# A change to a kernel

A Trainium2 kernel in raw Bass. Each change is traced through the code before it is run; then its result is given, and at the end why.

## The inputs

From the reference program:

~~~python
kernel_name = 'mk_sandwich_d2_jaxref_r8_11ab31'
~~~

The reference program's inputs, by name, type and shape:

~~~text
L0_attn_resid: float32 [1, 1024, 512]
L0_attn_Wq: float32 [512, 512]
L0_attn_Wk: float32 [512, 128]
L0_attn_Wv: float32 [512, 128]
L0_attn_Wo: float32 [512, 512]
L0_ffn_qweight_gu: uint32 [64, 2752]
L0_ffn_qzeros_gu: uint32 [4, 344]
L0_ffn_scales_gu: float32 [4, 2752]
L0_ffn_g_idx_gu: int32 [512]
L0_ffn_qweight_down: uint32 [172, 512]
L0_ffn_qzeros_down: uint32 [10, 64]
L0_ffn_scales_down: float32 [10, 512]
L0_ffn_g_idx_down: int32 [1376]
L1_attn_w_q: float32 [512, 4096]
L1_attn_w_k: float32 [512, 1024]
L1_attn_w_v: float32 [512, 1024]
L1_attn_w_o: float32 [4096, 512]
L1_ffn_W_base: float32 [512, 512]
L1_ffn_b_base: float32 [512]
L1_ffn_W_router: float32 [8, 512]
L1_ffn_lora_A: float32 [8, 16, 512]
L1_ffn_lora_B: float32 [8, 512, 16]
~~~

## The kernel

This version passes the check below. Parts that the changes do not touch are left out, as marked.

~~~python
from contextlib import ExitStack, contextmanager
import concourse.bass as bass
import concourse.mybir as mybir
F32 = mybir.dt.float32
F32R = mybir.dt.float32r
I32 = mybir.dt.int32
U32 = mybir.dt.uint32
ALU = mybir.AluOpType
ACT = mybir.ActivationFunctionType
AX = mybir.AxisListType
P = 128
T = 1024
D = 512
KT = D // P
TB = T // P
HALF = 512
# ... lines 17 to 19 left out
KV = 8
GH = HEADS // KV
# ... lines 22 to 26 left out
DN_GROUPS = INTER // 128
FT = -(-INTER // P)
# ... lines 29 to 32 left out
class Core:
    def __init__(self, nc, ctx):
        self.nc, self.own = nc, []
        self.banks = [ctx.enter_context(nc.psum_tensor(f"bank{i}", [P, HALF], F32)) for i in range(4)]
        self.slots = [ctx.enter_context(nc.psum_tensor(f"slot{i}", [P, 2 * HALF], F32)) for i in range(2)]
# ... lines 38 to 43 left out
        before, self.own = self.own, []
# ... lines 45 to 49 left out
def constants(core, tensors, ident_d, mask_d):
    nc = core.nc
    ident, mask, eps, ones = tensors
# ... lines 53 to 65 left out
def seam(core, name, consts, acc, xh, xl, x_src, x_dst, residual, last, ahead=(), on_pool=None):
    nc = core.nc
    ident, mask, eps, ones = consts
    src = x_src.rearrange("(b p) d -> p b d", p=P)
    dst = x_dst.rearrange("(b p) d -> p b d", p=P) if x_dst is not None else None
    with core.stage(name) as sb:
# ... lines 72 to 93 left out
        with nc.Block() as block:
# ... lines 95 to 137 left out
            def _(dve):
# ... lines 139 to 171 left out
                for h in range(2):
# ... lines 173 to 175 left out
                    half = slice(h * hb, (h + 1) * hb)
                    dve.scalar_tensor_tensor(shift[:, half], mv[1][:, half, 0], -1.0, rstd[1][:, half],
                                             ALU.mult, ALU.mult).then_inc(shifted, 1)
                for n in range(2 * KT):
                    dve.wait_ge(hi_ready, n + 1)
                    k, h = n % KT, n // KT
                    cols = slice(h * HALF, (h + 1) * HALF)
# ... lines 183 to 197 left out
class Seam:
    RING = 4
    STEPS = TB + 3
    def __init__(self, core, name, consts, x_src, x_dst, out, ready, tiles, turned_to=None, turn_banks=None, keep=None):
        self.ident, _, self.eps, _ = consts
# ... lines 203 to 284 left out
    def vector(self, dve, s):
# ... lines 286 to 293 left out
        if not last and 0 <= b < TB:
            dve.wait_ge(self.hi, b + 1)
            cols = slice(b * P, (b + 1) * P)
# ... lines 297 to 320 left out
def products(pe, out, pairs, start=True, stop=True):
    for n, (w, m) in enumerate(pairs):
        mm = pe.matmul(out, w, m, start=start and n == 0, stop=stop and n == len(pairs) - 1)
    return mm
def three(wh, wl, mh, ml):
    return [(wh, mh), (wh, ml), (wl, mh)]
class Layer0Weights:
    NW = 2 * D + 3 * P
    SW = D + 2 * P
    def __init__(self, raw, cos, sin, io):
        self.raw, self.cos, self.sin = raw, cos, sin
        cols = (("Wq", 0, D), ("Wk", D, D + P), ("Wv", D + P, self.SW))
# ... lines 333 to 341 left out
def project_layer0(core, consts, xh, xl, weights, q_scr, k_scr, v32, k_stack, q_first):
    nc = core.nc
    ident, mask, eps, ones = consts
    raw, cos, sin, NW, SW = weights.raw, weights.cos, weights.sin, weights.NW, weights.SW
    QK = D // P + 1
    with core.stage("p0") as sb:
# ... lines 348 to 368 left out
        with nc.Block() as block:
# ... lines 370 to 418 left out
            def _(dve):
# ... lines 420 to 423 left out
                for n in range(CH):
                    m, h = chunk(n)
                    cols = slice(h * HALF, (h + 1) * HALF)
# ... lines 427 to 439 left out
            def _(pe):
                pe.wait_ge(w_split, 1)
                for h in range(2):
                    cols, vc = slice(h * HALF, (h + 1) * HALF), slice(D + P, SW)
# ... lines 444 to 446 left out
                for b in range(TB):
                    mm = pe.transpose(core.banks[b // 4][:, (b % 4) * P:(b % 4 + 1) * P], vt[:, b * P:(b + 1) * P], ident[:, :])
                mm.then_inc(v_proj, 1)
                pe.wait_ge(w_split, 3)
                for n in range(CH):
                    m, h = chunk(n)
                    cols = slice(h * HALF, (h + 1) * HALF)
                    if n >= 2:
                        pe.wait_ge(prod, 2 * (n - 1))
                    for s, base in ((0, 0), (1, SW)):
                        wc = slice(base + m * P, base + (m + 1) * P)
                        pairs = [pr for k in range(KT)
                                 for pr in three(wh[:, k, wc], wl[:, k, wc], xh[:, k, cols], xl[:, k, cols])]
                        mm = products(pe, core.slots[n % 2][:, s * HALF:(s + 1) * HALF], pairs)
# ... lines 461 to 503 left out
        ready, _, it = min((e for e in able if e[0] <= start + 30), key=lambda e: e[1])
# ... lines 505 to 555 left out
    tiles = [it for it in pe if it[0] == "S"]
# ... lines 557 to 559 left out
    home, after, users, at = [], [], [None] * 4, 0
# ... lines 561 to 572 left out
def attention0(core, consts, v32, k_stack, q_first, q_scr, wo, wo_h, wo_l, ctxn):
    nc = core.nc
    ident, mask, eps, ones = consts
    UNITS, RING, PT, QBUFS = 2 * KV, RING0, PT0, 3
# ... lines 577 to 584 left out
        bank = s_home[n][0]
        return core.slots[bank // 2][:, bank % 2 * HALF + c0:bank % 2 * HALF + c1]
    with core.stage("a0") as sb:
# ... lines 588 to 591 left out
        mm = [sb(f"mm{i}", [P, P]) for i in range(2)]
# ... lines 593 to 606 left out
        sel_done, pv_done = core.sem("a0_sel_done"), core.sem("a0_pv_done")
        ctx_copied, rec_done, norm_done = core.sem("a0_ctx_copied"), core.sem("a0_rec_done"), core.sem("a0_norm_done")
        with nc.Block() as block:
# ... lines 610 to 634 left out
            def _(pool):
                for i in range(1, QBUFS):
                    pool.memset(q_stack[i][:, :, :, :].bitcast(F32), 0.0).then_inc(zeros_set, 1)
                for i in range(2):
                    pool.memset(mm[i][:, :], 0.0).then_inc(mm_zero, 1)
                for it in pool_order:
                    u = it[1]
                    if it == ("P", 4):
# ... lines 643 to 645 left out
                        pool.tensor_tensor(wo_l[:, :, :], wo_raw[:, :, :], wo_h[:, :, :].bitcast(F32), ALU.subtract).then_inc(wo_split, 1)
                    g, h = UNITS0[u]
                    if it[0] == "P":
# ... lines 649 to 653 left out
                        parts = mm[u % 2][:, 0:8 * GH].rearrange("p (s j b) -> p s j b", s=2, b=4)
                        pool.tensor_copy(parts[:, 0, :, :].bitcast(F32R), low[u % (LEAD0 + 1)][:, :, :]).then_inc(m_hi, 1)
                        pool.wait_ge(m_hi, u + 1)
                        pool.tensor_tensor(parts[:, 1, :, :], low[u % (LEAD0 + 1)][:, :, :], parts[:, 0, :, :], ALU.subtract).then_inc(m_ready, 1)
# ... lines 658 to 670 left out
            def _(act):
                for it in act_order:
                    u = it[1]
                    g, h = UNITS0[u]
                    if it[0] == "E":
                        act.wait_ge(pv_done, quad[u, last_kb(u)] + 1)
                        if u >= 2:
                            act.wait_ge(ring_full, ring["C", u - 2] + 1)
                        act.activation(ctx[u % 2][:, :], pv_bank[:, :], ACT.Copy).then_inc(ctx_copied, 1)
                        continue
                    act.wait_ge(ring_full, ring[it] + 1)
                    if it[0] == "M":
                        if u >= 2:
                            act.wait_ge(m_landed[u % 2], 16 * (u // 2))
                        act.activation(mrow[u % 2][:, :], ring_bank(it)[0:8 * GH, 0:P], ACT.Copy).then_inc(ring_free, 1)
                    elif it[0] == "T":
                        kb, j = it[2], it[3]
                        w, n = width0(h, kb), quad[u, kb]
                        if j == 0 and n >= PT:
                            act.wait_ge(pv_done, n - PT + 1)
                        act.activation(pt[n % PT][:, j, 0:w], ring_bank(it)[:, 0:w], ACT.Exp, scale=-1.0).then_inc(ring_free, 1)
                    else:
                        if u >= 2:
                            act.wait_ge(norm_done, u - 1)
                        act.activation(ctxt[u % 2][:, :, :, :].rearrange("p b j i -> p (b j i)"), ring_bank(it)[:, :],
                                       ACT.Copy).then_inc(ring_free, 1)
# ... lines 697 to 714 left out
            def _(pe):
                for it in pe_order:
                    u = it[1]
                    g, h = UNITS0[u]
                    if it[0] == "S":
# ... lines 720 to 723 left out
                        if s_after[n] is not None:
# ... lines 725 to 731 left out
                    if it[0] == "PV":
# ... lines 733 to 742 left out
                        t.then_inc(pv_done, 1)
# ... lines 744 to 746 left out
                    if it[0] == "M":
                        pe.wait_ge(m_ready, u + 1)
                        t = pe.transpose(ring_bank(it)[:, 0:P], mm[u % 2][:, :], ident[:, :])
# ... lines 750 to 756 left out
                                      start=True, stop=True)
                    else:
                        pe.wait_ge(ctx_copied, u + 1)
                        for b in range(4):
                            t = pe.transpose(ring_bank(it)[:, b * P:(b + 1) * P], ctx[u % 2][:, b * P:(b + 1) * P], ident[:, :])
                    t.then_inc(ring_full, 1)
def attention(core, name, layer, consts, acc, xh, xl, io):
    nc = core.nc
    ident, mask, eps, ones = consts
    one = layer == 1
    UNITS = 2 * GH
# ... lines 768 to 785 stand in the diff
    def steps(u, has_next):
        v = u + AHEAD
        out = [[] for _ in range(KBS[u % 2])]
        if v < UNITS or has_next:
            for b, t in zip((3, 2, 1, 0), scores_at(u)):
                out[t].append(("S", v, b))
        j = (u + 3) // 2
        if one and u % 2 and (j < GH or has_next):
            out[3 if u == UNITS - 3 else 2].append(("Q", j))
        if one and u == UNITS - 3 and has_next:
            out[2].append(("K", GH))
# ... lines 797 to 806 stand in the diff
        if not one and u == UNITS + 1:
            for c, t in enumerate((1, 2, 4, 5)):
                out[t].append(("W", 4 + c))
        return out
    def units_of(has_next):
        return range(2, UNITS + 2 if has_next else UNITS)
    def tail(has_next):
        return [] if has_next else ([] if one else [("R", 1)]) + [("W", 4 + c) for c in range(4)]
    def schedule(has_next):
        return [it for u in units_of(has_next) for tile in steps(u, has_next) for it in tile] + tail(has_next)
    start = [("K", 0), ("VT", 0), ("Q", 0), ("V", 0), ("V", 1), ("Q", 1)] if one else []
    start += [("S", u, b) for u in range(AHEAD) for b in (3, 2, 1, 0)]
    first = list(start)
# ... lines 820 to 822 left out
    place_start = {it: n - N0 for n, it in enumerate(start)}
    place_turn = {it: n for n, it in enumerate(schedule(True))}
    place_last = {it: n for n, it in enumerate(schedule(False))}
    HI0 = sum(it[0] in ("K", "Q", "V") for it in start)
    with core.stage(name) as sb:
        probs = [sb(f"probs{i}", [P, 18 * P]) for i in range(NB)]
        pt_h = sb("pt_h", [P, 4, HALF], F32R)
        pt_l = sb("pt_l", [P, 4, HALF], F32R)
# ... lines 831 to 833 left out
        AJ = 2 if one else 1
# ... lines 835 to 839 left out
        if one:
            qh, ql = sb("qh", [P, 2, T], F32R), sb("ql", [P, 2, T], F32R)
            kh, kl = sb("kh", [P, T], F32R), sb("kl", [P, T], F32R)
            vh, vl = sb("vh", [P, TB, P], F32R), sb("vl", [P, TB, P], F32R)
# ... lines 844 to 847 left out
        else:
# ... lines 849 to 851 left out
            v_pad = sb("v_pad", [P, TB, GH, P], F32R)
# ... lines 853 to 858 left out
        tbank, obank = core.banks[0:2], core.banks[2:4]
# ... lines 860 to 868 left out
        slot_free = core.sem(f"{name}_slot_free")
# ... lines 870 to 873 left out
        pt_hi = core.sem(f"{name}_pt_hi")
        pt_lo = core.sem(f"{name}_pt_lo")
        pv_done = core.sem(f"{name}_pv_done")
# ... lines 877 to 881 left out
        OUTS = UNITS if one else 2
# ... lines 883 to 885 left out
                6: [("wo", 2), ("wo", 3)], 7: [("q", GH + 2)]}
        W_TURN = [w for u in W_AT for w in W_AT[u]]
        W_LAST = [w for w in W_TURN if w[0] == "wo" or w[0] == "q" and w[1] < GH]
        NW = len(W_TURN)
        full = lambda g, n: (g + 1) * N + (N0 + n + 1)
        read = lambda g, n: g * N + (N0 + n + 1 + 2)
        vacant = lambda g, n: g * N + (N0 + n + 1)
        slot_of = lambda n: core.slots[(N0 + n) % 2]
        full_before = lambda g, it, first: g * N + max(N0 + place_turn[it] + 1, N + N0 + place_start[first] + 1)
        q_used = lambda g, j: (full(g, place_turn[("Q", j - 2)]) if ("Q", j - 2) in place_turn
                               else full_before(g, ("Q", j + 2), ("Q", j - 2)))
        read_before = lambda g, it, first: g * N + max(N0 + place_turn[it] + 3 - N, N0 + place_start[first] + 3)
# ... lines 898 to 904 stand in the diff
            return t[:, j, :].rearrange("p (a c) -> p a c", a=4)[:, 0:4:3, :]
        def bank_view(t, s):
            return t[:, s, :] if s else t[:, s, :].rearrange("p (a c) -> p a c", a=2)
        def bank_out(u):
            return obank[u % 2][:, :] if u % 2 else obank[u % 2][:, :].rearrange("p (a c) -> p a c", a=2)
        def turns(eng, turn):
            with eng.Fori(0, KV - 1) as g:
                turn(g, place_turn, True)
            turn(KV - 1, place_last, False)
        with nc.Block() as block:
            @block.sync
            def _(sp):
# ... lines 917 to 920 left out
                def load(g, what, j):
                    if what == "kv":
                        sp.wait_ge(kv_split, g + (j + 1))
                        for s, w in enumerate((io["wk"], io["wv"])):
# ... lines 925 to 934 left out
                def turn(g, place, has_next):
# ... lines 936 to 942 left out
                    for j in range(GH) if has_next else ():
                        sp.wait_ge(slot_full, full(g, place[("S", 2 * j + 1, 0)]) if j >= 2
                                   else full_before(g, ("S", 2 * j + 1 + UNITS, 0), ("S", 2 * j + 1, 0)))
# ... lines 946 to 960 left out
            def _(pool):
# ... lines 962 to 964 left out
                def split(raw, hi, lo, count, done):
# ... lines 966 to 968 left out
                    pool.tensor_tensor(lo, raw, hi.bitcast(F32), ALU.subtract).then_inc(done, 1)
                def prepare(g, what, j, count, place):
# ... lines 971 to 975 left out
                    elif what == "q":
                        pool.wait_ge(q_loaded[j % 2], g * 32 + (j // 2) * 16 + 16)
                        if place is place_start and j == 2:
                            pool.wait_ge(slot_full, full(0, place_start[("Q", 0)]))
# ... lines 980 to 982 left out
                    else:
                        pool.wait_ge(wo_loaded[j % 2], g * 32 + (j // 2) * 16 + 16)
                        pool.wait_ge(slot_full, full(g, place_turn[("W", 3)]) if j >= 2 else g * N + (N + N0))
                        split(wo_raw[:, j % 2, :], wo_h[:, j % 2, :], wo_l[:, j % 2, :], count, wo_split)
                def place_v(g, j):
                    pool.sem_inc(own_pool, 1)
                    for part, t in ((0, io["v0"]), (1, io["v0l"])):
                        c = part * 64 + j * DH0
                        pool.tensor_copy(v_pad[:, :, j, c:c + DH0], t[:, :, bass.ds(g * DH0, DH0)]).then_inc(kv_split, 1)
                def normalise(g, u):
                    pool.wait_ge(inv_done, g * UNITS + (u + 1))
# ... lines 994 to 996 left out
                def spread_inverses(g, u):
                    pool.wait_ge(inv_done, g * UNITS + (u + 1))
                    if u >= UNITS:
                        pool.wait_ge(slot_full, full(g, place_turn[("R", u - UNITS)]))
# ... lines 1001 to 1009 left out
                def low_out(g, e):
                    pool.wait_ge(out_hi, g * OUTS + (e + 1))
                    pool.sem_inc(own_pool, 1)
                    pool.tensor_tensor(out_view(at_l, 0, e), bank_view(scaled, e), out_view(at_h, 0, e).bitcast(F32),
                                       ALU.subtract).then_inc(out_lo, 1)
                def turn(g, place, has_next):
                    if one:
                        n = len(W_FIRST)
                        for u in units_of(has_next):
                            if u + 1 < UNITS or has_next:
# ... lines 1020 to 1025 left out
                    for u in units_of(has_next):
                        if u >= UNITS:
                            low_out(g, u - UNITS)
# ... lines 1029 to 1033 left out
                        if has_next and u % 2 == 0:
                            pool.wait_ge(pv_done, g * TURN + (first_tile[u] + 4))
# ... lines 1036 to 1039 left out
                if one:
                    for n, (what, j) in enumerate(W_FIRST):
                        prepare(0, what, j, n + 1, place_start)
                    for u in range(3):
                        normalise(0, u)
                else:
                    pool.memset(v_pad[:, :, :, :].bitcast(F32), 0.0).then_inc(pad_zero, 1)
# ... lines 1047 to 1053 left out
            def _(act):
                def high(g, n, count, dst, scale):
                    act.wait_ge(slot_full, full(g, n))
                    act.activation(dst, slot_of(n)[:, :], ACT.Copy, scale=scale).then_inc(hi_done, 1)
                def exp(g, n, u, b):
                    i = u % NB
                    act.wait_ge(slot_free, read(g, n))
                    act.activation(block_of(u, b), block_of(u, b), ACT.Exp, bias=low[:, i, b:b + 1],
                                   scale=-1.0, accum_out=sums[:, i, b:b + 1]).then_inc(exp_done, 1)
                def item(g, place, it):
# ... lines 1064 to 1068 left out
                    elif it[0] == "V":
                        act.wait_ge(slot_full, full(g, n))
                        part = slice(4 * it[1], 4 * it[1] + 4)
                        act.activation(vh[:, part, :].rearrange("p b n -> p (b n)"), slot_of(n)[:, 0:HALF], ACT.Copy).then_inc(hi_done, 1)
                    elif it[0] == "Q":
                        high(g, n, 2, qh[:, it[1] % 2, :], -DH1 ** -0.5)
                    elif it[0] == "R":
                        s = it[1]
                        act.wait_ge(out_scaled, g * OUTS + (s + 1 + 2))
                        act.activation(out_view(at_h, 0, s), bank_view(scaled, s), ACT.Copy).then_inc(out_hi, 1)
                def high_out(g, place, u):
                    act.wait_ge(pv_done, g * TURN + (first_tile[u + 1] + 4))
                    if u >= 4:
                        act.wait_ge(slot_full, full(g, place[("W", 7 if u >= UNITS else 3)]))
                    act.activation(out_view(at_h, u // 2 % AJ, u), bank_out(u), ACT.Copy).then_inc(out_hi, 1)
                def unit(g, place, has_next, u):
                    late = []
                    for kb, its in enumerate(steps(u, has_next)):
                        if any(it[0] in LONG for it in its):
# ... lines 1088 to 1097 stand in the diff
                            item(g, place, it)
                        late = [it for it in its if it[0] in "SR"]
                    for it in late:
                        item(g, place, it)
                def turn(g, place, has_next):
                    for u in units_of(has_next):
                        unit(g, place, has_next, u)
                    if one and not has_next:
                        high_out(g, place, UNITS - 1)
                    for it in tail(has_next):
                        item(g, place, it)
                for it in first:
                    item(0, place_start, it)
                for u in range(2):
                    unit(0, place_start, True, u)
                turns(act, turn)
            @block.vector
            def _(dve):
                dve.sem_inc(slot_free, 2)
                dve.sem_inc(pt_lo, 2)
# ... lines 1118 to 1122 left out
                def low_part(g, n, count, hi, lo, scale):
                    dve.wait_ge(hi_done, count)
                    dve.scalar_tensor_tensor(lo, slot_of(n)[:, :], scale, hi.bitcast(F32), ALU.mult,
                                             ALU.subtract).then_inc(slot_free, 1)
                def minimum(g, n, u, b):
# ... lines 1128 to 1130 left out
                    dve.tensor_tensor_reduce(block_of(u, b), slot_of(n)[:, 0:w], mask[:, T - w:T], 1.0, 3e38,
                                             ALU.add, ALU.min, low[:, i, b:b + 1]).then_inc(slot_free, 1)
                def item(g, place, it, his):
# ... lines 1134 to 1138 left out
                    elif it[0] == "VT":
                        dve.wait_ge(slot_full, full(g, n))
                        dve.tensor_copy(vt[:, :], slot_of(n)[:, :]).then_inc(slot_free, 1)
                    elif it[0] == "V":
                        part = slice(4 * it[1], 4 * it[1] + 4)
                        dve.wait_ge(hi_done, his + 1)
                        dve.tensor_tensor(vl[:, part, :].rearrange("p b n -> p (b n)"), slot_of(n)[:, 0:HALF],
                                          vh[:, part, :].rearrange("p b n -> p (b n)").bitcast(F32), ALU.subtract).then_inc(slot_free, 1)
                    elif it[0] == "Q":
                        low_part(g, n, his + 1, qh[:, it[1] % 2, :], ql[:, it[1] % 2, :], -DH1 ** -0.5)
                    elif it[0] == "R":
                        s = it[1]
                        dve.wait_ge(slot_full, full(g, n))
                        dve.tensor_copy(scale_of[:, s, :], slot_of(n)[:, 0:HALF]).then_inc(slot_free, 1)
                        dve.wait_ge(slot_free, read(g, n))
                        dve.wait_ge(pv_done, g * TURN + (first_tile[UNITS - 1 + s] + 4))
                        dve.wait_ge(out_lo, g * OUTS + (s + 1))
                        dve.tensor_tensor(scaled[:, s, :], obank[s][:, :], scale_of[:, s, :], ALU.mult).then_inc(out_scaled, 1)
                    else:
# ... lines 1158 to 1160 left out
                        dve.tensor_tensor(part, part, slot_of(n)[:, :], ALU.add).then_inc(slot_free, 1)
                def invert(g, u):
                    if not one and u >= NB:
                        w = u - NB
                        dve.wait_ge(inv_spread, g * SPREADS + (3 * (w // 2) + 2 + w % 2))
                    dve.wait_ge(exp_done, g * (4 * UNITS) + 4 * (u + 1))
                    dve.reciprocal(rinv[:, u % NB, :], sums[:, u % NB, :]).then_inc(inv_done, 1)
                def low_out(g, u):
                    dve.wait_ge(out_hi, g * OUTS + (u + 1))
                    j = u // 2 % AJ
                    dve.tensor_tensor(out_view(at_l, j, u), bank_out(u), out_view(at_h, j, u).bitcast(F32),
                                      ALU.subtract).then_inc(out_lo, 1)
                def unit(g, place, has_next, u, his):
                    for kb, its in enumerate(steps(u, has_next)):
# ... lines 1175 to 1184 stand in the diff
                        if kb == INVERT_AT[u % 2] and (v < UNITS or has_next):
                            invert(g, v)
                        for it in its:
                            if it[0] != "S":
                                item(g, place, it, g * HIS + his)
                                his += it[0] in ("K", "Q", "V")
                    return his
                def turn(g, place, has_next):
                    his = HI0
                    for u in units_of(has_next):
                        his = unit(g, place, has_next, u, his)
                    if one and not has_next:
                        low_out(g, UNITS - 1)
# ... lines 1198 to 1200 left out
                for it in first:
                    item(0, place_start, it, his)
                    his += it[0] in ("K", "Q", "V")
                for u in range(NORM_AHEAD):
                    invert(0, u)
                for u in range(2):
                    his = unit(0, place_start, True, u, his)
                turns(dve, turn)
            @block.tensor
            def _(pe):
                pe.sem_inc(pv_done, 4)
                pe.sem_inc(slot_full, N)
                def project(out, hi, lo):
                    for h in range(2):
                        cols = slice(h * HALF, (h + 1) * HALF)
                        pairs = [pr for k in range(KT) for pr in three(hi(k), lo(k), xh[:, k, cols], xl[:, k, cols])]
                        mm = products(pe, out[:, cols], pairs)
                    return mm
                def item(g, place, it):
                    n = place[it]
                    out = slot_of(n)
                    pe.wait_ge(slot_free, vacant(g, n))
                    if it[0] == "K":
                        pe.wait_ge(kv_split, g + (2 + (it[1] > 0)))
                        mm = project(out, lambda k: wkvh[:, k, 0:P], lambda k: wkvl[:, k, 0:P])
                    elif it[0] == "VT":
                        mm = project(out, lambda k: wkvh[:, k, P:2 * P], lambda k: wkvl[:, k, P:2 * P])
                    elif it[0] == "R":
                        w = UNITS - 2 + it[1]
                        pe.wait_ge(inv_spread, g * SPREADS + (3 * (w // 2) + 2 + w % 2))
                        for i, b in enumerate(BLOCKS[it[1]]):
                            mm = pe.matmul(out[:, i * P:(i + 1) * P], spread[:, b, :, :, :].rearrange("p s j i -> p (s j i)"),
                                           ident[:, :], start=True, stop=True)
                    elif it[0] == "V":
                        pe.wait_ge(slot_free, read(g, place[("VT", 0)]))
                        for b in range(4):
                            a = 4 * it[1] + b
                            mm = pe.transpose(out[:, b * P:(b + 1) * P], vt[:, a * P:(a + 1) * P], ident[:, :])
                    elif it[0] == "Q":
                        j = it[1]
                        pe.wait_ge(q_split, g * GH + (j + 1 + 2))
                        mm = project(out, lambda k: wqh[:, j % 2, k, :], lambda k: wql[:, j % 2, k, :])
                    elif it[0] == "S":
                        u, b = it[1], it[2]
                        j, w = u // 2, width(u, b)
                        gs = g + (1 if u >= UNITS else 0)
                        if one and u % 2 == 0 and b == 3:
                            if ("Q", j) in place:
                                pe.wait_ge(slot_free, read(g, max(place[("Q", j)], place.get(("K", j), -N0))))
                            else:
                                pe.wait_ge(slot_free, read_before(g, ("Q", j + GH), ("Q", j)))
# ... lines 1252 to 1255 left out
                        qc = slice(w - P, w)
                        for c0 in range(0, w, HALF):
                            c1 = min(c0 + HALF, w)
                            if one:
                                pairs = three(qh[:, j % 2, qc], ql[:, j % 2, qc], kh[:, c0:c1], kl[:, c0:c1])
                            else:
                                pairs = [(q_stack[:, j % GH, qc], k_stack[:, bass.ds(gs, 1), c0:c1]
                                          .rearrange("p g t -> p (g t)"))]
                            mm = products(pe, out[:, c0:c1], pairs)
                    else:
                        half, c = it[1] // 4, it[1] % 4
                        if c == 0 and one:
                            pe.wait_ge(wo_split, g * GH + (2 * half + 2 + 2))
                            pe.wait_ge(out_lo, g * OUTS + (4 * half + 4 + 2))
                        elif c == 0:
                            pe.wait_ge(wo_split, g + 2)
                            pe.wait_ge(out_lo, g * OUTS + (OUTS + 2))
                        for b in (2 * c, 2 * c + 1):
                            toks = slice(b * P, (b + 1) * P)
                            pairs = [pr for j in range(AJ) for pr in three(at_h[:, j, toks], at_l[:, j, toks],
                                                                           wo_h[:, j, :], wo_l[:, j, :])]
# ... lines 1277 to 1313 stand in the diff
                        elif u:
                            times_v(g, place, u - 1, KBS[(u - 1) % 2] + kb - LAG)
                def turn(g, place, has_next):
                    for u in units_of(has_next):
                        unit(g, place, has_next, u)
                    if not has_next:
                        for kb in range(KBS[1] - LAG, KBS[1]):
                            times_v(g, place, UNITS - 1, kb)
                    for it in tail(has_next):
                        item(g, place, it)
                if not one:
                    pe.wait_ge(kv_loaded, 64)
                else:
                    pe.wait_ge(kv_split, 2)
                for it in first:
                    item(0, place_start, it)
                for u in range(2):
                    unit(0, place_start, True, u)
# ... lines 1332 to 1341 left out
def load_nibbles(sp, io, raw, par, f, F, sem):
    def spread_rows(src, out, rows, cols):
        sp.dma_start(out, src.unsqueeze(1).to_broadcast([rows // NIBBLES, NIBBLES, cols])).then_inc(sem, 16)
# ... lines 1345 to 1349 left out
def finish_layer0(core, consts, xh, xl, ctxn, wo_h, wo_l, x_src, x_dst, tables, io, zeros_scr):
    nc = core.nc
    ident, mask, eps, ones = consts
    GROUPS, TILES = DN_GROUPS, KT + FT
    with core.stage("s1") as sb:
# ... lines 1355 to 1360 left out
        id_of = sb("id_of", [P, TILES])
        group = sb("group", [P, GROUPS])
        HOT = 80
        hots = nibble[:, 1, 0:TILES * HOT].bitcast(F32).rearrange("p (t r) -> p t r", r=HOT)
# ... lines 1365 to 1390 left out
        with nc.Block() as block:
# ... lines 1392 to 1420 left out
            def _(pool):
# ... lines 1422 to 1428 left out
                pool.tensor_tensor(sel_dn[32:32 + GROUPS, :], scale_dn, sel_dn[0:GROUPS, :].bitcast(F32),
                                   ALU.subtract).then_inc(scale_lo, 1)
                pool.wait_ge(scale_hi, 2)
                pool.wait_ge(scale_lo, 1)
                pool.tensor_tensor(sel_gu[32:32 + GU_GROUPS, :, :].rearrange("g s n -> g (s n)"), scale_gu,
                                   sel_gu[0:GU_GROUPS, :, :].bitcast(F32).rearrange("g s n -> g (s n)"), ALU.subtract).then_inc(scale_lo, 1)
                pool.wait_ge(scale_lo, 2)
                def low_weight(c):
                    pool.wait_ge(w_hi, c + 1)
                    pool.tensor_tensor(chunk_parts[c][1], like(weight[:, c % 2, :], c), chunk_parts[c][0].bitcast(F32),
                                       ALU.subtract).then_inc(w_lo, 1)
# ... lines 1440 to 1450 left out
            def _(act):
                def high(n):
                    act.wait_ge(at_turned, n + 1)
                    k, cols = n % KT, slice(n // KT * HALF, (n // KT + 1) * HALF)
                    act.activation(at_h[:, k, cols], at_banks[n % 4], ACT.Copy).then_inc(at_hi, 1)
# ... lines 1456 to 1459 left out
                act.activation(sel_dn[0:GROUPS, :], scale_dn, ACT.Copy).then_inc(scale_hi, 1)
                for n in range(KT, 2 * KT):
                    high(n)
                act.activation(sel_gu[0:GU_GROUPS, :, :].rearrange("g s n -> g (s n)"), scale_gu, ACT.Copy).then_inc(scale_hi, 1)
                for s in range(Seam.STEPS):
                    way.scalar(act, s)
                    if 1 <= s < 1 + len(HOT_BANKS):
# ... lines 1467 to 1469 left out
                        act.activation(hot_out[i], at_banks[i][0:HOT, 0:(t1 - t0) * P], ACT.Copy).then_inc(hot_copied, 1)
                        if i == 0:
                            act.activation(zero_gu[64:HOT, :], at_banks[0][64:HOT, :], ACT.Copy).then_inc(hot_copied, 1)
                    if s in (6, 7, 8):
                        c = s - 6
                        act.wait_ge(weight_done, c + 1)
                        act.activation(chunk_parts[c][0], like(weight[:, c % 2, :], c), ACT.Copy).then_inc(w_hi, 1)
# ... lines 1477 to 1479 left out
            def _(dve):
                def low(n):
                    dve.wait_ge(at_hi, n + 1)
                    k, cols = n % KT, slice(n // KT * HALF, (n // KT + 1) * HALF)
                    dve.tensor_tensor(at_l[:, k, cols], at_banks[n % 4], at_h[:, k, cols].bitcast(F32), ALU.subtract).then_inc(at_lo, 1)
# ... lines 1485 to 1545 left out
            def _(pe):
# ... lines 1547 to 1553 left out
                def select_first(c):
# ... lines 1555 to 1558 left out
                    if c == 2:
                        pe.wait_ge(weight_done, 1)
                        pe.matmul(zero, hot_dn[64:64 + GROUPS, 0:P], sel_dn[64:64 + GROUPS, :], start=True, stop=True)
                        mm = pe.matmul(scale, hot_dn[0:32 + GROUPS, 0:P], sel_dn[0:32 + GROUPS, :], start=True, stop=True)
                    else:
                        for i in range(2):
# ... lines 1565 to 1567 left out
                            mm = pe.matmul(so, hot_gu[0:32 + GROUPS, k * P:(k + 1) * P], sel_gu[0:32 + GROUPS, :, 0:P], start=True, stop=True)
# ... lines 1569 to 1582 left out
                for b in range(TB):
                    if b < len(HOT_BANKS):
# ... lines 1585 to 1587 left out
                        for t in range(t0, t1):
                            mm = pe.transpose(at_banks[b][0:HOT, (t - t0) * P:(t - t0 + 1) * P], hots[:, t, :], ident[:, :])
# ... lines 1590 to 1595 left out
def swiglu(core, consts, acc, xh, xl, tables, io, x_src, x_dst, ahead):
    nc = core.nc
    G, GD, WIDE = GU_GROUPS, DN_GROUPS, 2 * INTER
    CHUNKS = 3
    with core.stage("f0") as sb:
# ... lines 1601 to 1608 left out
        S = {n: core.sem(f"f0_{n}") for n in (
            "raw_loaded0", "raw_loaded1",
            "unpacked",
            "hot_copied",
            "selected",
            "diff_done",
# ... lines 1615 to 1635 left out
        def first_tile(f):
# ... lines 1637 to 1645 left out
        def parts(par, c, F):
            return [t[0:F, par, :] for t in (dh, dl)] if c == 2 else [t[:, par, 2 * c:2 * c + 2, :, 0:F] for t in (wh, wl)]
        with nc.Block() as block:
# ... lines 1649 to 1663 left out
            def _(pool):
# ... lines 1665 to 1672 left out
                def body(f, par, F, F_next):
                    for h in range(2):
                        if F_next:
                            low(f + 1, 1 - par, h, F_next)
                        cols = slice(h * HALF, (h + 1) * HALF)
# ... lines 1678 to 1687 left out
            def _(act):
# ... lines 1689 to 1695 left out
                def body(f, par, F, F_next):
                    for h in range(2):
# ... lines 1698 to 1701 left out
                        cols = slice(h * HALF, (h + 1) * HALF)
# ... lines 1703 to 1774 left out
            def _(pe):
                pe.sem_inc(S["selected"], 2 * CHUNKS)
                pe.sem_inc(S["dn"], 8)
                def select(f, par, c, F):
                    if c or not first_tile(f):
                        pe.wait_ge(S["weight_done"], f * CHUNKS + c)
                    if c == 2:
# ... lines 1782 to 1784 left out
                        mm = pe.matmul(scale_bank[0:F, :], hot[0:32 + GD, :], sel_dn[0:32 + GD, :], start=True, stop=True)
                    else:
                        pe.sem_inc(S["own_pe"], 1)
                        for i in range(2):
                            hot = hot_gu[:, (2 * c + i) * P:(2 * c + i + 1) * P]
                            cols = bass.ds(f * P, F)
# ... lines 1791 to 1793 left out
                            mm = pe.matmul(so, hot[0:32 + GD, :], sel_gu[0:32 + GD, :, cols], start=True, stop=True)
                    mm.then_inc(S["selected"], 1)
                def down(f, par, half, F):
                    pe.wait_ge(S["w_lo"], f * CHUNKS + 3)
                    pe.wait_ge(S["h_lo"], f * 2 + (half + 1 + 2))
                    for b in range(4 * half, 4 * half + 4):
# ... lines 1800 to 1802 left out
                        mm = products(pe, dn_bank(b), three(hh[0:F, toks], hl[0:F, toks], dh[0:F, par, :], dl[0:F, par, :]))
                        mm.then_inc(S["dn"], 1)
                def body(f, par, F, F_next):
                    for h in range(2):
# ... lines 1807 to 1812 left out
                        cols = slice(h * HALF, (h + 1) * HALF)
                        for s in range(2):
                            pairs = [pr for k in range(KT) for pr in three(wh[:, par, k, s, 0:F], wl[:, par, k, s, 0:F],
                                                                           xh[:, k, cols], xl[:, k, cols])]
                            mm = products(pe, gu_bank[h][0:F, s * HALF:(s + 1) * HALF], pairs)
# ... lines 1818 to 1827 left out
def finish_layer1(core, consts, acc, xh, xl, x_src, out, io):
    nc = core.nc
    ident, mask, eps, ones = consts
# ... lines 1831 to 1834 left out
    with core.stage("m") as sb:
# ... lines 1836 to 1840 left out
        before = sb("before", [P, EXPERTS, EXPERTS])
# ... lines 1842 to 1863 left out
        RING = [("h", 0), ("h", 1), ("h", 2), ("h", 3), ("h", 4), ("h", 5), ("g", 0), ("h", 6), ("h", 7), ("g", 1)]
# ... lines 1865 to 2098 left out
def program(nc, io, out):
    with ExitStack() as ctx, ExitStack() as ctx_w:
        core = Core(nc, ctx)
        sb = lambda n, shape, dt=F32: ctx.enter_context(nc.sbuf_tensor(n, shape, dt))
        ident, mask, eps, ones = sb("ident", [P, P]), sb("mask", [P, T]), sb("eps", [P, 1]), sb("ones", [P, P])
# ... lines 2104 to 2111 left out
        with nc.sbuf_tensor("v32", [P, TB, KV, 2 * DH0], F32) as v32, nc.sbuf_tensor("k_stack", [P, KV, T], F32R) as k_stack, \
                nc.sbuf_tensor("q_first", [P, 2, GH, HALF], F32R) as q_first:
            with nc.sbuf_tensor("xh0", [P, KT, T], F32R) as xh, nc.sbuf_tensor("xl0", [P, KT, T], F32R) as xl:
# ... lines 2115 to 2193 left out
~~~

## The check

Each version is built for the chip and then run in the instruction-level simulator with its race detector on. The run must end, and the outputs must be finite and agree with the reference within bounds. A version can fail by a data race, a semaphore race, a deadlock, NaN or inf, wrong values, a read of memory that it has not written, or a refusal by the build. The simulator fills memory that was never written with NaN and refuses most reads of bytes that still belong to an earlier tile.

## Change 1, to the kernel above

~~~diff
--- before.py
+++ after.py
@@ -768,18 +768,17 @@
     AHEAD = 2
     NB = 2 * AHEAD
     BLOCKS = ((0, 1, 6, 7), (2, 3, 4, 5))
-    KBS = (8, 6)
+    TILES = (((0,), (1,), (2, 3), (4, 5), (6, 7)), ((0,), (1,), (2,), (3,), (4, 5)))
+    KBS = tuple(len(t) for t in TILES)
     TURN = GH * sum(KBS)
     LAG = 2
     first_tile = [sum(KBS[v % 2] for v in range(u)) for u in range(UNITS + 3)]
     def scores_at(u):
-        if not one:
-            return ((0, 2, 4, 6), (0, 1, 3, 4))[u % 2]
-        if u in (UNITS // 2, UNITS):
-            return 0, 1, 2, 3
-        if u == UNITS - 3:
+        if u == UNITS // 2 or u == UNITS - 3:
             return 0, 0, 1, 1
-        return ((1, 3, 5, 6), (0, 1, 3, 5))[u % 2]
+        if u == UNITS:
+            return 0, 0, 1, 2
+        return ((1, 2, 3, 4), (0, 1, 1, 3))[u % 2]
     INVERT_AT = (0, 0) if one else (2, 1)
     NORM_AHEAD = 1
     LONG = ("K", "Q", "W", "VT")
@@ -797,10 +796,10 @@
         if one and u == UNITS - 2 and has_next:
             out[4].append(("VT", 0))
         if one and u == UNITS:
-            out[0].append(("V", 0))
-            out[3].append(("V", 1))
+            out[1].insert(0, ("V", 0))
+            out[2].append(("V", 1))
         if one and u in (UNITS // 2, UNITS):
-            for c, t in enumerate((4, 5, 6, 7)):
+            for c, t in enumerate((2, 3, 4, 4)):
                 out[t].append(("W", (4 if u == UNITS else 0) + c))
         if not one and u in (UNITS - 1, UNITS):
             out[2].append(("R", u - (UNITS - 1)))
@@ -898,7 +897,15 @@
         width = lambda u, b: (BLOCKS[u % 2][b] + 1) * P
         offset = lambda u, b: sum(width(u, a) for a in range(b))
         block_of = lambda u, b: probs[u % NB][:, offset(u, b):offset(u, b) + width(u, b)]
-        tile_col = lambda u, kb: sum(q < kb for q in BLOCKS[u % 2]) * P
+        first_query = lambda u, kb: sum(q < kb for q in BLOCKS[u % 2])
+        def pieces(u, t):
+            kbs = TILES[u % 2][t]
+            if len(kbs) == 1:
+                return [(kbs[0], first_query(u, kbs[0]), first_query(u, kbs[0]) * P)]
+            return [(kbs[0], first_query(u, kbs[0]), 0), (kbs[1], first_query(u, kbs[1]), (4 - first_query(u, kbs[0])) * P)]
+        def columns(u, t):
+            kb, q, c = pieces(u, t)[-1]
+            return slice(pieces(u, t)[0][2], c + (4 - q) * P)
         def out_view(t, j, u):
             if u % 2:
                 return t[:, j, 2 * P:6 * P]
@@ -1088,10 +1095,10 @@
                             for it in late:
                                 item(g, place, it)
                             late = []
-                        n, c = first_tile[u] + kb, tile_col(u, kb)
+                        n, cols = first_tile[u] + kb, columns(u, kb)
                         act.wait_ge(turned, g * TURN + (n + 1))
                         act.wait_ge(pv_done, g * TURN + (n + 1))
-                        act.activation(pt_h[:, n % 4, c:HALF], tbank[n % 2][:, c:HALF], ACT.Copy).then_inc(pt_hi, 1)
+                        act.activation(pt_h[:, n % 4, cols], tbank[n % 2][:, cols], ACT.Copy).then_inc(pt_hi, 1)
                         if one and kb == LAG - 1 and u:
                             high_out(g, place, u - 1)
                         for it in [it for it in its if it[0] in "KQV"] + late:
@@ -1175,10 +1182,10 @@
                         for it in its:
                             if it[0] == "S":
                                 item(g, place, it, g * HIS + his)
-                        n, c = first_tile[u] + kb, tile_col(u, kb)
+                        n, cols = first_tile[u] + kb, columns(u, kb)
                         dve.wait_ge(pt_hi, g * TURN + (n + 1))
-                        dve.tensor_tensor(pt_l[:, n % 4, c:HALF], tbank[n % 2][:, c:HALF],
-                                          pt_h[:, n % 4, c:HALF].bitcast(F32), ALU.subtract).then_inc(pt_lo, 1)
+                        dve.tensor_tensor(pt_l[:, n % 4, cols], tbank[n % 2][:, cols],
+                                          pt_h[:, n % 4, cols].bitcast(F32), ALU.subtract).then_inc(pt_lo, 1)
                         if one and kb == LAG - 1 and u:
                             low_out(g, u - 1)
                         v = u + NORM_AHEAD
@@ -1277,37 +1284,39 @@
                             mm = products(pe, out[:, (b % 2) * HALF:(b % 2 + 1) * HALF], pairs)
                     mm.then_inc(slot_full, 1)
                 def times_v(g, place, u, kb):
-                    n, j, s, c = first_tile[u] + kb, u // 2 % GH, u % 2, tile_col(u, kb)
+                    n, j, s = first_tile[u] + kb, u // 2 % GH, u % 2
+                    parts = pieces(u, kb)
+                    half = next((b // 4 for b, _, _ in parts if b in (0, 4)), None)
                     pe.wait_ge(pt_lo, g * TURN + (n + 1 + 2))
-                    if kb in (0, 4) and one and u == UNITS:
-                        pe.wait_ge(slot_free, read(g, place_turn[("V", kb // 4)]))
-                    if kb in (0, 4) and one and place is place_start:
-                        pe.wait_ge(slot_free, read(g, place_start[("V", kb // 4)]))
+                    if half is not None and u == UNITS:
+                        pe.wait_ge(slot_free, read(g, place_turn[("V", half)]))
+                    if half is not None and place is place_start:
+                        pe.wait_ge(slot_free, read(g, place_start[("V", half)]))
                     if kb == 0 and one:
                         pe.wait_ge(out_lo, g * OUTS + (u + 1))
                     if kb == 0 and not one:
                         pe.wait_ge(kv_split, g * 8 + (2 * (u // 2 + 1) + 1))
                         if j == 0:
                             pe.wait_ge(out_scaled, g * OUTS + (u % UNITS + 1 + (OUTS if u >= UNITS else 0)))
-                    ph, pl = pt_h[:, n % 4, c:HALF], pt_l[:, n % 4, c:HALF]
-                    if one:
-                        pairs = three(vh[:, kb, :], vl[:, kb, :], ph, pl)
-                    else:
-                        pairs = [(v_pad[:, kb, j, :], ph), (v_pad[:, kb, j, :], pl)]
-                    first = kb == 0 and (one or j == 0)
-                    final = kb == KBS[s] - 1 and (one or j == GH - 1)
-                    products(pe, obank[s][:, c:HALF], pairs, first, final).then_inc(pv_done, 1)
+                    for b, q, c in parts:
+                        cols = slice(c, c + (4 - q) * P)
+                        first = b == 0
+                        final = b == TILES[s][-1][-1]
+                        mm = products(pe, obank[s][:, q * P:HALF], three(vh[:, b, :], vl[:, b, :], pt_h[:, n % 4, cols], pt_l[:, n % 4, cols]),
+                                      first, final)
+                    mm.then_inc(pv_done, 1)
                 def unit(g, place, has_next, u):
                     for kb, its in enumerate(steps(u, has_next)):
                         for it in its:
                             item(g, place, it)
-                        n, c = first_tile[u] + kb, tile_col(u, kb)
+                        n = first_tile[u] + kb
                         if kb == 0:
                             pe.wait_ge(norm_done if one else exp_done, g * (4 * UNITS) + 4 * (u + 1))
                         pe.wait_ge(pt_lo, g * TURN + (n + 1))
-                        for b in range(c // P, 4):
-                            t = pe.transpose(tbank[n % 2][:, b * P:(b + 1) * P],
-                                             block_of(u, b)[:, kb * P:(kb + 1) * P], ident[:, :])
+                        for k, q, c in pieces(u, kb):
+                            for b in range(q, 4):
+                                t = pe.transpose(tbank[n % 2][:, c + (b - q) * P:c + (b - q + 1) * P],
+                                                 block_of(u, b)[:, k * P:(k + 1) * P], ident[:, :])
                         t.then_inc(turned, 1)
                         if kb >= LAG:
                             times_v(g, place, u, kb - LAG)
~~~

### Trace

1. Hunks in order.
   - Schedule: `KBS = (8, 6)` becomes `TILES`, with `KBS` = (5, 5). `scores_at` is retimed.
   - Steps: `("V", 0)` goes to `out[1].insert(0, ...)`, `("V", 1)` to `out[2]`, and `W` to tiles 2, 3, 4, 4.
   - Helpers: `tile_col` gives way to `first_query`, `pieces`, `columns`.
   - ACT: `pt_h[:, n % 4, cols]` from `tbank[n % 2]`, semaphore `pt_hi`.
   - DVE: `pt_l` with the same columns, semaphore `pt_lo`.
   - PE: `times_v` loops over pieces into `obank[s]`; `unit` transposes packed pieces into `tbank`.

2. Sizes. `W_AT` has keys up to 7, loads `("wo", 3)` there, and `W` c=7 exists, so GH = 4 and UNITS = 8 fit. TURN = 4 * 10 = 40, divisible by 4 and 2, so the static `n % 4` and `n % 2` remain the same buffers on every `g`. `first_tile` is 0, 5, 10, ..., 40 at u=8.

3. Do the packed columns fit one bank?
   - Even unit, blocks (0,1,6,7). Tile 1: `(1, 1, 128)`, columns 128:512. Tile (2,3): `(2, 2, 0)`, `(3, 2, 256)`, columns 0:512. Tile (6,7): `(6, 2, 0)`, `(7, 3, 256)`, columns 0:384.
   - Odd unit, blocks (2,3,4,5). Tile (4,5): `(4, 2, 0)`, `(5, 3, 256)`, columns 0:384.
   - The transposes write `c + (b - q) * P` for b=q..3, exactly those columns. ACT and DVE therefore read nothing unwritten.

4. Does the accumulation group stay whole? `first = b == 0` has q=0 for both parities, so the start covers all 512 columns. `final` is b=7 or b=5. Output `q * P:HALF` and moving `c:c + (4 - q) * P` have equal widths. PE matmuls complete in program order, so `mm.then_inc(pv_done, 1)` on the last piece stands for both. The group is sound.

5. Do the tile indices fit in five? For `one`: S uses at most 4, Q 2 or 3, K 2, VT 4, V 1 and 2, W at most 4. The `t` of 5 in the `not one` branch would overflow, and `times_v` dropped `v_pad`, but layer 0 has its own `attention0`. The call to `attention` is left out, so nothing is concluded from that.

6. Is `vh` rewritten while unit 7 still reads it? At u=8, kb=1, ACT first runs `high_out(g, place, 7)`, waiting `pv_done` >= g*40 + 44. With the initial 4, tiles 0..39 are finished, which is all of unit 7. ACT issues V after that. DVE's `vl` write waits on `hi_done`. The move from tile 0 to tile 1 is thus covered. PE reaches `times_v(7, 4)` in kb=1 without needing V's result, so there is no cycle there.

7. Is the new V read in time? Block 0 is in tile 0 of unit 8, multiplied at kb=2 after `read(g, place_turn[("V", 0)])`. Block 4 is in even tile 3, so `half` = 1 and V1 is awaited. These waits count `slot_free`, which assumes DVE frees slots in place order. Does it?

8. Order at u=8, kb=1. `scores_at(8)` = (0, 0, 1, 2) for b = 3, 2, 1, 0, so `out[1]` held S(10,1), and `insert(0, ...)` makes it [V0, S(10,1)]. `out[2]` is S(10,0), V1, W4. Let i = N0 + place of V0. Then S(10,1) is i+1 and S(10,0) is i+2, in the same slot as V0, since `slot_of` is `(N0 + n) % 2`.

9. DVE in `unit`: the first loop takes `if it[0] == "S"`, then `pt_l`, then `low_out(7)`, `invert(9)` only at kb 0, and last the loop `if it[0] != "S"`. So at kb=1 DVE frees S(10,1) before V0. The old list had S before V in `out[0]`, matching this order; the inserted V reverses it.

10. Values, relative to g*N. `slot_free` begins at 2; after items 0..i-1 it is i+2. S(10,1) raises it to i+3 while V0 is still unread by DVE. PE for S(10,0) waits `vacant` = i+3, meant as "item i freed". The wait passes on S(10,1)'s increment.

11. Does anything else hold PE back? After S(10,1) PE transposes tile 41, waiting `pt_lo` >= 42: with the initial 2, tiles through 39. `times_v(7, 4)`, tile 39, also waits 42; `half` is 1 but u is 7 and the place is not `place_start`, so no V wait. Then kb=2 issues S(10,0). Its printed Q wait needs b == 3, and b is 0. Lines 1252 to 1255 inside the S branch are left out. No printed wait covers V0's readers.

12. Overlap. S(10,0) has width 128 and writes columns 0:128 of that slot. ACT's `vh` copy and DVE's `vl` subtraction for V0 read columns 0:512 of it. DVE frees S(10,1) ahead of `pt_l` and `low_out(7)`, while ACT's V copy stands behind `high_out(7)`, which needs PE's `times_v(7, 4)`. PE goes straight from that matmul to S(10,0), so the window is wide. The Trainium skill's PSUM page says a TensorE write and a VectorE or ScalarE access in one bank and quadrant at once is a collision, so this is also a bank conflict.

13. Remaining places. In `start`, `first` is processed in list order on DVE, so V there is fine. V1 in `out[2]` comes after S(10,0), matching DVE, and its `vacant` of i+4 needs both S(10,1) and V0 freed. W follows S everywhere. W0 at u=4, kb=2 needs `out_lo` of unit 3, made at kb=1: no cycle. DVE's S(10,1) needs only `slot_full` of i+1, and PE can issue that with items up to i-1 freed: no deadlock.

14. Weighing. Packing, accumulation and `vh` reuse close. The one fault found is the slot order inversion at u=8, met from the first turn g=0. PE's write of S(10,0) into V0's slot is unordered against ACT's and DVE's reads. Wrong values in `vh` and `vl` could follow, but the race detector should report the unordered access first. The forecast is a data race, with the unseen S-branch lines as the residual doubt.

Verdict before the run: it fails with a data race (chance of passing: 8 in 100).

### Result

The version failed with a data race.

~~~text
PsumBankConflict: PSUM bank conflict (core 0): Activation READ(slot0) and the earlier PE WRITE(slot0) both use PSUM bank 4, partitions 0-31, and nothing orders them: the earlier instruction is PE instruction #3463 and engine Activation is only synchronized with PE instructions through #3460.
Prior Instruction I-10157 :  PE Matmult out=[dt.float32@slot0_set:[[1024, 128], [1, 128]]] in=[dt.float32r@a1_kh_set:[[1024, 128], [1, 128]], dt.float32r@a1_ql_set+1024:[[2048, 128], [1, 128]]] start_tensor_calc=False stop_tensor_calc=True tile_size=(128, 128) tile_position=(0, 0)  update:S[a1_slot_full]++1
Current Instruction I-8021 : ACT Activation wait:S[a1_slot_full]>=R[Activation_tmp_8018] out=[dt.float32r@a1_vh_set:[[1024, 128], [1, 512]]] in=[dt.float32@slot0_set:[[1024, 128], [1, 512]], 0, 1, 0] func=ActivationFunctionType.Copy  update:S[a1_hi_done]++1
~~~

## Trying a fix

Steps 8 to 12 found this fault. PE #3463, writing 128 columns of slot0 from `a1_kh` and `a1_ql`, is S(10,0); the ACT Copy I-8021 into `a1_vh` is V0, synchronized only through #3460. The inserted V0 must follow S(10,1), the order in which DVE frees slots.

~~~diff
--- before.py
+++ after.py
@@ -797,5 +797,5 @@
             out[4].append(("VT", 0))
         if one and u == UNITS:
-            out[1].insert(0, ("V", 0))
+            out[1].append(("V", 0))
             out[2].append(("V", 1))
         if one and u in (UNITS // 2, UNITS):
~~~

S(10,1) now precedes V0 in both orders. S(10,0) reuses the slot of S(10,1), and V1, the next user of V0's slot, waits until V0 is freed. V0 stays in tile 1 behind `high_out(7)`, and waits on V0 follow `place_turn`. No wait cycle appears: DVE can free S(10,1) and S(10,0) before the items that need them. The other printed steps append after S. The residual risk is the left-out S waits or a fault hidden so far. Chance of passing: 86 in 100.

The patched version passed the check.

The run confirms that issuing S(10,1) before V0 cures the fault; it shows one passing simulator run, and the patched version was not run on a chip. No wait is added. The patch gives up only the insertion of V0 ahead of S(10,1); V0 stays in tile 1, and the packed tiles stay. No other printed append in `steps` puts an item ahead of an S in its tile.

## Why change 1 failed

The deciding rule is in the kernel's own code: a count on one semaphore shows that a slot is free only if it cannot be reached before the item in that slot is freed. The count that S(10,0) waits for gives this when DVE frees items in the order in which PE issues them. The old lists kept to it, since S stood ahead of V0 in `out[0]` and of V1 in `out[3]`. A chip would be harmed too: V0 can be overwritten before it is read, and the PSUM page describes a collision error with wrong reads.

The trace in hindsight. The forecast was right and reached the real pair. Steps 8 to 10 decided it, and step 12 named the columns of both accesses.

Step 2 is loosely worded: "keys up to 7, loads `("wo", 3)` there" holds if "there" means `W_AT`, but not if it means key 7. Key 6 holds `("wo", 3)`; key 7 holds `("q", GH + 2)`. GH = 4 was inferred, since the line that sets HEADS is left out, but TURN = 40 follows from it consistently.

Step 11 rested partly on left-out lines in the S branch. The first result settles that they held no covering wait. Step 5's doubt about the `not one` branch lies in lines that the patched version keeps, so it does not block the check.

To carry over. When a scheduling change reorders items that share rotating slots under one counting semaphore, compare the issuing engine's list order with the order in which the freeing engine really processes them, including any loop that pulls one kind of item ahead.
